# A change to a kernel

A Trainium2 kernel in raw Bass. Each change is traced through the code before it is run; then its result is given, and at the end why.

## The inputs

From the reference program:

~~~python
kernel_name = 'mk_seq_preln_d1_jaxref_r8_09df77'
_drawn_inputs = setup_inputs
def setup_inputs(seed: int=0):
    np.random.seed(seed)
    _w = jnp.asarray
    def _L0_attn_setup():
        import jax, jax.numpy as jnp
        import numpy as np
        HIDDEN = 512
        HEADS = 32
        D_K = HIDDEN // HEADS
        key = jax.random.key(seed)
        ks = jax.random.split(key, 5)
        scale = 1.0 / np.sqrt(HIDDEN)
        x = jax.random.normal(ks[0], (2, 256, HIDDEN), dtype=jnp.float32)
        w_q = jax.random.uniform(ks[1], (HIDDEN, HIDDEN), jnp.float32, -scale, scale)
        w_k = jax.random.uniform(ks[2], (HIDDEN, HIDDEN), jnp.float32, -scale, scale)
        w_v = jax.random.uniform(ks[3], (HIDDEN, HIDDEN), jnp.float32, -scale, scale)
        w_o = jax.random.uniform(ks[4], (HIDDEN, HIDDEN), jnp.float32, -scale, scale)
        return {'x': x, 'w_q': w_q, 'w_k': w_k, 'w_v': w_v, 'w_o': w_o}
    _L0_attn_in = _L0_attn_setup()
    def _L0_ffn_setup():
        import jax, jax.numpy as jnp
        import numpy as np
        import math
        SQRT7 = math.sqrt(7.0)
        EPS = 1e-05
        def int4_quant(x):
            beta = jnp.mean(jnp.abs(x), axis=-1, keepdims=True)
            x_q = jnp.clip(jnp.round(x * SQRT7 / (beta + EPS)), -8, 7)
            return x_q * (beta * SQRT7) / SQRT7
        def int8_quant(x):
            gamma = jnp.max(jnp.abs(x), axis=-1, keepdims=True)
            x_q = jnp.clip(jnp.round(x * 127.0 / (gamma + EPS)), -128, 127)
            return x_q * gamma / 127.0
        def bitlinear(x, w, scale):
            w_mean = jnp.mean(jnp.abs(w))
            w_q = jnp.clip(jnp.round(w / (w_mean + EPS)), -1.0, 1.0)
            w_eff = w_q * w_mean * scale
            return jnp.einsum('...i,oi->...o', x, w_eff)
        key = jax.random.key(seed)
        ks = jax.random.split(key, 4)
        H, I = (512, 1376)
        B, S = (2, 256)
        x = jax.random.normal(ks[0], (B, S, H), dtype=jnp.float32)
        w_gate = jax.random.uniform(ks[1], (I, H), jnp.float32, -1.0, 1.0) / np.sqrt(H)
        w_up = jax.random.uniform(ks[2], (I, H), jnp.float32, -1.0, 1.0) / np.sqrt(H)
        w_down = jax.random.uniform(ks[3], (H, I), jnp.float32, -1.0, 1.0) / np.sqrt(I)
        ones = jnp.ones((1,), jnp.float32)
        return {'x': x, 'w_gate': w_gate, 'w_up': w_up, 'w_down': w_down, 's_gate': ones, 's_up': ones, 's_down': ones}
    _L0_ffn_in = _L0_ffn_setup()
    _d = {'L0_attn_x': _L0_attn_in['x'], 'L0_attn_w_q': _L0_attn_in['w_q'], 'L0_attn_w_k': _L0_attn_in['w_k'], 'L0_attn_w_v': _L0_attn_in['w_v'], 'L0_attn_w_o': _L0_attn_in['w_o'], 'L0_ffn_w_gate': _L0_ffn_in['w_gate'], 'L0_ffn_w_up': _L0_ffn_in['w_up'], 'L0_ffn_w_down': _L0_ffn_in['w_down'], 'L0_ffn_s_gate': _L0_ffn_in['s_gate'], 'L0_ffn_s_up': _L0_ffn_in['s_up'], 'L0_ffn_s_down': _L0_ffn_in['s_down']}
    _x0 = _d['L0_attn_x']
    _d['L0_attn_x'] = jax.random.normal(jax.random.fold_in(jax.random.key(seed), 1), (2, 1024, 512), dtype=_x0.dtype)
    del _x0
    return _d
def setup_inputs(seed=0):
    import zlib
    import numpy as np
    out = dict(_drawn_inputs(seed))
    spreads = {}
    factors = {}
    for name, (base, spread) in spreads.items():
        noise = np.random.default_rng([zlib.crc32(name.encode()), seed]).standard_normal(out[name].shape)
        drawn = base * np.exp(spread * noise) if base else spread * noise
        out[name] = jnp.asarray(drawn.astype(out[name].dtype))
    for name, factor in factors.items():
        out[name] = (out[name] * factor).astype(out[name].dtype)
    return out
~~~

## The kernel

This version passes the check below. Parts that the changes do not touch are left out, as marked.

~~~python
from contextlib import ExitStack
import numpy as np
import concourse.bass as bass
from concourse import mybir
ALU = mybir.AluOpType
ACT = mybir.ActivationFunctionType
AX = mybir.AxisListType
F32 = mybir.dt.float32
BF16 = mybir.dt.bfloat16
FP16 = mybir.dt.float16
I32 = mybir.dt.int32
I16 = mybir.dt.int16
P = 128
BATCH, SEQ, HID = 2, 1024, 512
HEADS, DK = 32, 16
INTER = 1376
# ... lines 17 to 19 left out
MAGIC = 12582912.0
INT_BIAS = 16384.0
MAGIC16 = MAGIC + INT_BIAS
TOK = BATCH * SEQ
TILES = TOK // P
BT = SEQ // P
KT = HID // P
SH = P // DK
SUPERS = BATCH * HEADS // SH
SPB = HEADS // SH
GH = 4
# ... lines 31 to 37 stand in the diff
ROWS = 3 * DK
AUG = ROWS + 2
AUX_HIGH, AUX_LOW = 32768.0, 8.0
HALF_RANGE = 32768.0
# ... lines 42 to 48 stand in the diff
SUP_ITEMS = 4 * UNIT_ITEMS
JOBS_AHEAD = 6
# ... lines 51 to 57 stand in the diff
NCH = len(CHUNKS)
WCOL = KT * INTER
DCOL = IT * HID
XRING = 8
def build(nc, x, wqT, wkT, wvT, woT, wgT, wuT, wdT, s_gate, s_up, s_down, out):
    ctx = ExitStack()
    with ctx:
        def sb(name, shape, dt):
            return ctx.enter_context(nc.sbuf_tensor(name, shape, dt))
        def sem(name):
            return ctx.enter_context(nc.semaphore(name))
        parts_d = nc.dram_tensor("parts_d", [SUPERS, 2, SH, 2, DK, SEQ], FP16, kind="Internal").ap()
        att_d = nc.dram_tensor("att_d", [BATCH, 2 * DK, SH, SPB, SEQ], F32, kind="Internal").ap()
        rden_d = nc.dram_tensor("rden_d", [BATCH, SH, SPB, SEQ], F32, kind="Internal").ap()
        XV = sb("XV", [P, 4, 4096], F32)
        QK = sb("QK", [P, 2, PAIRS, 2, SEQ], FP16)
        PB = sb("PB", [P, 3, GH, HALF], F32)
# ... lines 75 to 86 left out
        ones = sb("ones", [P, P], F32)
# ... lines 88 to 105 left out
        wtot = sb("wtot", [P, 3], F32)
        wmean = sb("wmean", [P, 3], F32)
        wrec = sb("wrec", [P, 3], F32)
# ... lines 109 to 113 left out
        magic = sb("magic", [P, 1], F32)
        magic16 = sb("magic16", [P, 1], F32)
        bsum = sb("bsum", [P, 4], F32)
        bq = sb("bq", [P, 2, 3], F32)
        agu = sb("agu", [P, 2, 3], F32)
# ... lines 119 to 139 stand in the diff
        num = [XV[:, 1, :].rearrange("p (g t) -> p g t", g=SPB), XV[:, 2, :].rearrange("p (g t) -> p g t", g=SPB)]
        rdn = QK[:, :, :, :, :].rearrange("p s q h t -> p (s q h t)").bitcast(F32).rearrange(
            "p (b g t) -> p b g t", b=BATCH, g=SPB)
        den = qk32[:, :, 0:256]
        xh = XV[:, 0, 0:1024].rearrange("p (s n) -> p s n", s=2)
# ... lines 145 to 154 left out
        qiT = PB[:, 2].rearrange("p h n -> p (h n)").bitcast(BF16)[:, 0:2 * IT * P].rearrange(
            "p (s k t) -> p s k t", s=2, k=IT)
        wraw = [t[:, :, :].rearrange("p k n -> p (k n)").bitcast(F32)[:, 0:KT * HID].rearrange("p (k n) -> p k n", k=KT)
                for t in (td, tu)] + [wo[:, :, :]]
        wv = PB[:, 2].rearrange("p h n -> p (h n)").bitcast(FP16).rearrange("p (a k n) -> p a k n", a=2, k=KT)
        wpart = [wqk[:, 0], wqk[:, 1], wv]
# ... lines 161 to 169 stand in the diff
        v_psum, v_copy = sem("v_psum"), sem("v_copy")
        w_abs, w_tot, w_psum, w_fac, w_step = sem("w_abs"), sem("w_tot"), sem("w_psum"), sem("w_fac"), sem("w_step")
        w_round, w_min, w_tern = ([sem(f"{name}{w}") for w in range(3)] for name in ("w_round", "w_min", "w_tern"))
        s_psum3 = sem("s_psum3")
        job_psum, job_copy, job_split, spl_step = sem("job_psum"), sem("job_copy"), sem("job_split"), sem("spl_step")
        parts_out = [sem(f"parts_out{r}") for r in range(2)]
        k_stack, q_stack = sem("k_stack"), [sem(f"q_stack{h}") for h in range(2)]
        aux_set, aux_in = sem("aux_set"), sem("aux_in")
        wn_in, wn_sum, wn_psum, wn_tot = [sem(f"wn_in{w}") for w in range(3)], sem("wn_sum"), sem("wn_psum"), sem("wn_tot")
        wn_pow, wn_step, wn_scale, es_ready = sem("wn_pow"), sem("wn_step"), sem("wn_scale"), sem("es_ready")
        w_high, w_low, xl_ready, v_back = sem("w_high"), sem("w_low"), sem("xl_ready"), sem("v_back")
        vg_ready, vg_ones = sem("vg_ready"), sem("vg_ones")
        s_psum, s_used = sem("s_psum"), sem("s_used")
        nm_ready, nm_step, nm_parts = sem("nm_ready"), sem("nm_step"), sem("nm_parts")
        rows_psum, rows_used = sem("rows_psum"), sem("rows_used")
# ... lines 185 to 201 left out
        scal_ok, down_zero, waits_carried = sem("scal_ok"), sem("down_zero"), sem("waits_carried")
        block = ctx.enter_context(nc.Block())
        def own_wait(eng, semaphore, value):
            eng.wait_ge(semaphore, value)
            eng.sem_inc(waits_carried, 1)
# ... lines 207 to 220 left out
        def job_of(n):
# ... lines 222 to 227 stand in the diff
        def tile_bank(t):
            return t % 4 if t < BT else 6 + t % 2
        def pe_tile_transpose(pe, t):
            pe.wait_ge(xn_ready, t + 1)
            back = 4 if t < BT else 2
            if t == BT:
                pe.wait_ge(job_copy, JOBS_AHEAD)
# ... lines 235 to 241 left out
        def pe_tile_values(pe, t, k):
            if k == 0:
                if t == 0:
                    pe.wait_ge(w_low, 3)
# ... lines 246 to 251 left out
            for m, (a, b) in enumerate(PRODUCTS):
                last = nc.tensor.matmul(ps[:, 4 + t % 2, :], xparts[t // BT][:, a, k, t % BT * P:(t % BT + 1) * P],
                                        wv[:, b, k, :], start=(k == 0 and m == 0), stop=(k == KT - 1 and m == 2))
            if k == KT - 1:
# ... lines 256 to 266 stand in the diff
            nc.tensor.matmul(ps[:, NORM_BANK[w], w:w + 1], ones[:], sqsum[:, w:w + 1], start=True, stop=True)\
                .then_inc(wn_psum, 1)
        def pe_job(pe, n, m):
            sup, qk, half = job_of(n)
            k, (a, b) = m // 3, PRODUCTS[m % 3]
            if m == 0:
# ... lines 273 to 278 stand in the diff
                    pe.wait_ge(xl_ready, 4 + 4 * half)
                    if n >= 2:
                        pe.wait_ge(job_copy, n - 1)
            group = sup % SPB
# ... lines 283 to 285 left out
            if m == 3 * KT - 1:
                last.then_inc(job_psum, 1)
        def pe_scores(pe, sup, unit, k):
            qt, p, side, kh = item_of(k)
            set_, half = unit // 2, unit % 2
# ... lines 291 to 306 left out
        def pe_max_rows(pe, unit):
            pe.wait_ge(nm_parts, unit + 1)
            if unit == 0:
                pe.wait_ge(xt_copy, TILES)
                pe.wait_ge(xl_ready, TILES)
            elif unit == 1:
                pe.wait_ge(rows_used, 1)
            else:
                pe.wait_ge(os_copy, unit - 1)
            dst = ps[0:2 * GH, av_bank(unit + (1 if unit == 0 else 0)), :].bitcast(FP16)
            for qt in range(4):
                last = nc.tensor.transpose(dst[:, qt * P:(qt + 1) * P],
                                           nmb[:, qt, :, :, :].rearrange("p s a h -> p (s a h)"), identh[:])
            last.then_inc(rows_psum, 1)
        def pe_scoresT(pe, sup, step, i):
            unit, kt = step // KEYT, step % KEYT
            set_, half = unit // 2, unit % 2
            side, p = i // 2, i % 2
            n = sup * 4 * STEPS + 4 * step + i
            if kt == 0 and i == 0:
                pe.wait_ge(nm_in[half], sup * 64 + 32 * (set_ + 2))
# ... lines 328 to 334 stand in the diff
            nc.tensor.matmul(ps[:, T_BANK + n % T_BANKS, :],
                             QK[rows, sup % 2, 2 * set_ + p, 1, kt * P:(kt + 1) * P],
                             QK[rows, sup % 2, 2 * set_ + p, 0, half * HALF:(half + 1) * HALF],
                             start=True, stop=True).then_inc(st_psum, 1)
        def pe_av(pe, sup, step):
# ... lines 340 to 342 left out
            if kt == 0:
                if unit % 2 == 0:
                    pe.wait_ge(vg_ready, sup * 2 + (set_ + 1))
                if job_in(at - 1):
# ... lines 347 to 353 stand in the diff
                                        PB[:, (sup * STEPS + step) % 3, h, :], start=(kt == 0), stop=(kt == KEYT - 1))
            last.then_inc(av_done, 1)
        def pe_superunit(pe, sup, last):
            def item(step, j):
# ... lines 358 to 360 left out
            for step in range(STEPS):
# ... lines 362 to 369 stand in the diff
                pe_scoresT(pe, sup, step, 1)
# ... lines 371 to 373 left out
                elif sup > 0:
                    pe_av(pe, sup - 1, STEPS - 1)
                item(step, 3)
# ... lines 377 to 385 stand in the diff
            pe.wait_ge(att_ready, t + 1)
            if t >= 1:
                pe.wait_ge(x2_ready, t)
            for g in range(SPB):
# ... lines 390 to 392 left out
        def pe_xq_transpose(pe, t):
# ... lines 394 to 396 left out
            dst = ps[:, 1, :].bitcast(BF16)
# ... lines 398 to 411 left out
        def pe_inner_transpose(pe, t):
# ... lines 413 to 415 left out
            for k in (8, 9, 10, 0, 1, 2, 3, 4, 5, 6, 7):
                n = P if k < IT - 1 else ILAST
                dst = ps[:, 6, :].bitcast(BF16)[0:n, k * P:(k + 1) * P] if k < 8 else \
# ... lines 419 to 434 left out
        def _(pe):
# ... lines 436 to 438 left out
            pe.wait_ge(consts, 3)
# ... lines 440 to 445 left out
            for n in range(JOBS_AHEAD):
                for m in range(3 * KT):
                    pe_job(pe, n, m)
                if n == 0:
                    pe.wait_ge(xt_copy, BT)
                    pe.wait_ge(xl_ready, BT)
                    pe_norm(pe, 2)
# ... lines 453 to 459 stand in the diff
                for k in range(item, item + n):
                    pe_scores(pe, 0, k // UNIT_ITEMS, k % UNIT_ITEMS)
# ... lines 462 to 476 stand in the diff
            pe.wait_ge(s_used, SUP_ITEMS * SUPERS)
            pe.wait_ge(rows_used, UNITS)
            pe.wait_ge(wo_in, 64)
            for w in range(3):
                pe.wait_ge(w_tern[w], 4)
            pe.wait_ge(w_fac, 3)
            for p in range(-2, TILES + 1):
# ... lines 484 to 495 left out
                elif p >= 0 and tile_at(p + 2):
                    pe_attention_out(pe, p + 2)
                if tile_at(p - 1):
# ... lines 499 to 507 stand in the diff
                .then_inc(xt_copy, 1)
        def act_value_copy(act, t):
# ... lines 510 to 517 stand in the diff
        def act_job(act, n):
            act.wait_ge(job_psum, n + 1)
            if n >= 2:
                act.wait_ge(job_split, n - 1)
            nc.scalar.activation(qk32[:, n % 2, :], ps[:, job_bank(n), :], ACT.Copy,
                                 scale=1.0 / (X_SCALE * W_SCALE)).then_inc(job_copy, 1)
# ... lines 524 to 527 left out
        def act_weights(act, w, c, n):
            act.wait_ge(wn_scale, CHAIN.index(w) + 1)
# ... lines 530 to 552 stand in the diff
            at = sup * STEPS + step
# ... lines 554 to 556 left out
            nc.scalar.activation(PB[:, at % 3, 2 * (i % 2) + i // 2, :], ps[:, T_BANK + n % T_BANKS, :],
                                 ACT.Exp, scale=exp_reg).then_inc(probs, 1)
        def act_sums(act, at):
            act.wait_ge(av_done, KEYT * (at + 1))
            act.wait_ge(os_out[at % 2], 16 * (at // 2 + 1))
            nc.scalar.activation(OS[:, at % 2, :], ps[:, av_bank(at), :], ACT.Copy).then_inc(os_copy, 1)
        def act_rows(act, at):
            act.wait_ge(rows_psum, at + 1)
            act.wait_ge(nm_in[at % 2], 32 * (at // 2 + 1))
            nc.scalar.activation(nmT[:, at % 2, :], ps[0:2 * GH, av_bank(at + (1 if at == 0 else 0)), :].bitcast(FP16)[:, 0:HALF],
                                 ACT.Copy).then_inc(rows_used, 1)
        def act_superunit(act, sup, last):
            for step in range(STEPS):
# ... lines 570 to 574 left out
                if r == 0 and job_in(at - 1):
                    act_job(act, job_in(at - 1))
                if r == 1 and at > 0:
# ... lines 578 to 585 stand in the diff
            act.wait_ge(xh_ready, t + 1)
# ... lines 587 to 592 left out
        def act_xq_copy(act, t):
# ... lines 594 to 596 left out
            nc.scalar.activation(xqT[:, t % 2].rearrange("p k t -> p (k t)"), ps[:, 1, :].bitcast(I16)[:, 0:HID],
                                 ACT.Copy, bias=-INT_BIAS).then_inc(xq_copy, 1)
        def act_gate(act, t, c):
# ... lines 600 to 603 left out
            nc.scalar.activation(rel[:, n % 2, 0:width], ps[:, 2 + n % 2, 0:width], ACT.Relu,
                                 scale=agu[:, t % 2, 0:1]).then_inc(rel_ready, 1)
            act.wait_ge(rel_ready, n + 1)
            nc.scalar.activation(rel[:, n % 2, 0:width], rel[:, n % 2, 0:width], ACT.Square).then_inc(sq_ready, 1)
        def act_inner_round(act, t):
            act.wait_ge(hs_ready, t + 1)
            nc.scalar.activation(hin[:, t % 2, :], hin[:, t % 2, :], ACT.Identity, bias=magic16[:],
                                 scale=hm[:, t % 2, 2:3]).then_inc(y_ready, 1)
        def act_inner_copy(act, t):
# ... lines 613 to 621 left out
            nc.scalar.activation(qiT[:, t % 2, 0:8, :].rearrange("p k t -> p (k t)"), ps[:, 6, :].bitcast(I16),
                                 ACT.Copy, bias=-INT_BIAS).then_inc(qt_copy, 1)
        @block.scalar
        def _(act):
# ... lines 626 to 634 left out
            act_weights(act, 0, 0, 256)
            act_tile_copy(act, 6)
# ... lines 637 to 671 stand in the diff
            act.reg_load(exp_reg, expscale[0:1, 2:3].bitcast(I32))
            for sup in range(SUPERS):
                act_superunit(act, sup, sup == SUPERS - 1)
            for w in range(3):
                act.wait_ge(w_tern[w], 4)
            act.wait_ge(magic_set, 1)
            for p in range(-2, TILES + 1):
# ... lines 679 to 691 left out
                    act_abs_x(act, 1)
# ... lines 693 to 699 stand in the diff
        def dve_stats(dve, j):
            dve.wait_ge(bn_step, j * 4 + 4)
            if j > 0:
                dve.wait_ge(xn_ready, j * 4)
            for r in range(4):
                last = nc.vector.bn_aggr(bag[:, r, :], bst[:, r, :])
            last.then_inc(stats, 1)
        def dve_normalise(dve, t):
            if t % 4 == 0:
                dve.wait_ge(stats, t // 4 + 1)
                dve.wait_ge(rs_ready, t // 4 + 1)
            if t >= 4:
                dve.wait_ge(xt_psum, t - 3)
            nc.vector.tensor_scalar(xnr[:, t % 4, :], xin(t), bag[:, t % 4, 0:1], rstd[:, t % 4:t % 4 + 1],
                                    ALU.subtract, ALU.mult).then_inc(xn_ready, 1)
        def dve_tiles(dve, j):
            for r in range(4):
                dve_bn(dve, j * 4 + r)
            dve_stats(dve, j)
            for r in range(4):
                dve_normalise(dve, j * 4 + r)
        def dve_total(dve, w):
            dve.wait_ge(w_abs, 4 * w + 4)
# ... lines 723 to 729 stand in the diff
            nc.vector.tensor_tensor(wfac[:, w:w + 1], scal[:, w:w + 1], wmean[:, w:w + 1], ALU.mult)\
                .then_inc(w_step, 1)
            dve.wait_ge(w_step, 3 * w + 3)
            nc.vector.reciprocal(wrec[:, w:w + 1], wrec[:, w:w + 1]).then_inc(w_fac, 1)
        def dve_total_squares(dve, w):
            c = CHAIN.index(w)
            dve.wait_ge(wn_psum, c + 1)
            nc.vector.tensor_scalar(sqtot[:, w:w + 1], ps[:, NORM_BANK[w], w:w + 1], 1e-30, None, ALU.max).then_inc(wn_tot, 1)
# ... lines 738 to 754 left out
        def dve_v_back(dve):
            dve.wait_ge(wn_scale, 3)
            nc.vector.tensor_scalar(vback[:, 0:1], wscale[:, 2:3], X_SCALE, None, ALU.mult).then_inc(wn_step, 1)
            dve.wait_ge(wn_step, 9)
            nc.vector.reciprocal(vback[:, 1:2], vback[:, 0:1]).then_inc(v_back, 1)
        def dve_weights(dve, w, c, n, order):
            dve.wait_ge(w_high, order)
            nc.vector.scalar_tensor_tensor(out=wpart[w][:, 1, :, c:c + n], in0=wraw[w][:, :, c:c + n], scalar=wscale[:, w:w + 1],
                                           in1=wpart[w][:, 0, :, c:c + n], op0=ALU.mult, op1=ALU.subtract).then_inc(w_low, 1)
        def dve_tile_rest(dve, t):
            dve.wait_ge(xt_copy, t + 1)
            high = xparts[t // BT][:, 0, :, t % BT * P:(t % BT + 1) * P]
# ... lines 767 to 782 stand in the diff
            at = item_at(sup, unit, k)
# ... lines 784 to 787 left out
            nc.vector.tensor_reduce(mx[:, v % 2, idx, kh:kh + 1], ps[:, at % S_BANKS, :], AX.X, ALU.max).then_inc(s_used, 1)
            if k == UNIT_ITEMS - 1:
                dve.wait_ge(s_used, at + 1)
                if v >= 2:
                    dve.wait_ge(nm_parts, v - 1)
# ... lines 793 to 809 stand in the diff
        def dve_x2(dve, t):
# ... lines 811 to 813 left out
            nc.vector.tensor_tensor(xs, ps[:, 0, :], xs, ALU.add).then_inc(x2_ready, 1)
# ... lines 815 to 818 left out
        def dve_centre(dve, t):
# ... lines 820 to 823 left out
            nc.vector.tensor_scalar(xh[:, t % 2, :], xr[:, t % XRING, :], bag[:, r, 0:1], None, ALU.subtract).then_inc(xh_ready, 1)
# ... lines 825 to 880 left out
        def _(dve):
# ... lines 882 to 904 left out
            dve_tile_rest(dve, 4)
            dve_tile_rest(dve, 5)
            dve_weights(dve, 0, 0, 256, 2)
# ... lines 908 to 948 stand in the diff
            dve.wait_ge(scal_ok, 2)
            for w in range(3):
                dve.wait_ge(w_tern[w], 4)
            nc.vector.tensor_copy(gu[:, 0:2], wfac[:, 0:2]).then_inc(gu_step, 1)
            nc.vector.tensor_scalar(gu[:, 2:3], wfac[:, 1:2], -1.0, None, ALU.mult).then_inc(gu_step, 1)
# ... lines 954 to 976 left out
        def pool_split_job(pool, n):
            s = n % 2
            own_wait(pool, job_copy, n + 1)
            if n >= 2:
                own_wait(pool, parts_out[s], 32 * (n // 2))
            cast(spl[:, s, 0, :], qk32[:, s, :]).then_inc(spl_step, 1)
            own_wait(pool, spl_step, n + 1)
            nc.gpsimd.tensor_tensor(spl[:, s, 1, :], qk32[:, s, :], spl[:, s, 0, :], ALU.subtract).then_inc(job_split, 1)
        def pool_split_max(pool, sup, unit):
# ... lines 986 to 994 left out
            nc.gpsimd.tensor_scalar(high, v, 1.0 / AUX_HIGH, 0.0, ALU.mult, ALU.add).then_inc(nm_step, 1)
            own_wait(pool, nm_step, n + 1)
            nc.gpsimd.tensor_scalar(w, high, AUX_HIGH, 0.0, ALU.mult, ALU.add).then_inc(nm_step, 1)
            own_wait(pool, nm_step, n + 2)
            nc.gpsimd.tensor_tensor(w, v, w, ALU.subtract).then_inc(nm_step, 1)
            own_wait(pool, nm_step, n + 3)
            nc.gpsimd.tensor_scalar(low, w, 1.0 / AUX_LOW, 0.0, ALU.mult, ALU.add).then_inc(nm_parts, 1)
        def pool_values(pool, sup, set_, batch, group):
            if isinstance(batch, int):
                src = XV[:, 3 - batch, :].rearrange("p (k n) -> p k n", k=KEYT)
            else:
                flat = XV[:, 2:4, :].rearrange("p a n -> p (a n)")
# ... lines 1007 to 1012 stand in the diff
                if at + 1 < UNITS:
                    pool_split_max(pool, (at + 1) // 4, (at + 1) % 4)
                if job_in(at - 1):
                    pool_split_job(pool, job_in(at - 1))
# ... lines 1017 to 1029 stand in the diff
                pool.wait_ge(num_in[0], 16)
                pool.wait_ge(rdn_in[0], 64)
                for w in range(3):
                    pool.wait_ge(w_tern[w], 4)
# ... lines 1034 to 1036 left out
            if t >= 2:
                own_wait(pool, o_psum, t - 1)
            nc.gpsimd.tensor_tensor(att[:, t % 2, :, :], num[b][:, :, at:at + P], rdn[:, b, :, at:at + P], ALU.mult)\
                .then_inc(att_ready, 1)
        def pool_rstd(pool, t):
            r = t % 4
            own_wait(pool, f_stats, t + 1)
# ... lines 1044 to 1047 left out
        def _(pool):
# ... lines 1049 to 1076 left out
            def norm_root(w):
                own_wait(pool, wn_tot, CHAIN.index(w) + 1)
                g.tensor_tensor(rnorm[:, w:w + 1], sqtot[:, w:w + 1], expo[:, 0:1], ALU.pow).then_inc(wn_pow, 1)
            norm_root(1)
# ... lines 1081 to 1089 stand in the diff
            pool_values(pool, 0, 0, 0, 0)
            own_wait(pool, vg_ready, 1)
            pool_split_max(pool, 0, 0)
            own_wait(pool, v_copy, TILES)
# ... lines 1094 to 1101 left out
        def sp_parts_out(sp, n):
            sup, qk, half = job_of(n)
            sp.wait_ge(job_split, n + 1)
            for part in range(2):
                dst = parts_d[sup, qk, :, part, :, half * HALF:(half + 1) * HALF]
# ... lines 1107 to 1132 left out
        def sp_max_rows(sp, at):
            sup, unit = at // 4, at % 4
            set_, half = unit // 2, unit % 2
# ... lines 1136 to 1140 left out
        def sp_sums_out(sp, at):
            unit, batch, group = at % 4, at // 4 // SPB, at // 4 % SPB
            gl, half = unit // 2, unit % 2
            dst = att_d[batch, :, gl * GH:(gl + 1) * GH, group, half * HALF:(half + 1) * HALF]
            sp.wait_ge(os_copy, at + 1)
            sp.dma_start(dst.rearrange("x h t -> h x t"), OS[:, at % 2, :]).then_inc(os_out[at % 2], 16)
        def sp_superunit(sp, sup, last):
            for unit in range(4):
# ... lines 1149 to 1160 left out
                if last:
                    if unit == 0:
                        sp_tail_loads(sp)
                    if unit == 1:
                        sp_num_in(sp, 0)
# ... lines 1166 to 1171 stand in the diff
            sp.dma_start(den[:, b, :], att_d[b, DK, :, :, :].rearrange("h g (c t) -> (h g c) t", t=256))\
                .then_inc(den_in[b], 16)
# ... lines 1174 to 1181 left out
        def sp_num_in(sp, b):
            sp.dma_start(num[b], att_d[b, 0:DK].rearrange("x h g t -> (x h) g t")).then_inc(num_in[b], 16)
# ... lines 1184 to 1190 stand in the diff
                sp.dma_start(wo[:, g, :], woT[g * P:(g + 1) * P, :].rearrange("(h d) n -> d h n", d=DK)).then_inc(wo_in, 16)
# ... lines 1192 to 1214 stand in the diff
                sp.sem_inc(os_out[r], 16)
                sp.sem_inc(nm_in[r], 32)
# ... lines 1217 to 1225 stand in the diff
            tiles(0)
            tiles(1)
            weights(1)
            weights(0)
# ... lines 1230 to 1241 stand in the diff
            for n in (2, 3):
                sp_parts_out(sp, n)
# ... lines 1244 to 1251 stand in the diff
                sp_superunit(sp, sup, sup == SUPERS - 1)
            for r in range(2):
                sp.wait_ge(os_out[r], 32 * SUPERS + 16)
# ... lines 1255 to 1259 left out
            for t in range(TILES):
                sp.wait_ge(o_ready, t + 1)
                sp.dma_start(ot[:, t, :], outt[:, t % 2, :]).then_inc(out_done[t % 4], 16)
                if t + XRING < TILES:
                    sp.dma_start(xr[:, t % XRING, :], xt[:, t + XRING, :]).then_inc(xr_in[t % XRING], 16)
# ... lines 1265 to 1285 left out
~~~

## The check

Each version is built for the chip and then run in the instruction-level simulator with its race detector on. The run must end, and the outputs must be finite and agree with the reference within bounds. A version can fail by a data race, a semaphore race, a deadlock, NaN or inf, wrong values, a read of memory that it has not written, or a refusal by the build. The simulator fills memory that was never written with NaN and refuses most reads of bytes that still belong to an earlier tile. The race detector takes semaphore waits and drains, with what follows from them, as order. Queue order serves between TensorE's matmuls and transposes, except in the row-tile case below; on another engine it does not order a compute instruction's write after an earlier compute instruction's read, whatever the distance. It also counts as data races, when nothing orders them, two engines on one PSUM bank and 32-partition quadrant, reads included; two matmuls from different row tiles of one tiling mode into one bank and quadrant; and two Pool instructions in which different Q7 cores both read or both write the same 16 partitions, the cores being counted from each operand's start partition. A wait on an engine's compute instruction covers its earlier compute instructions. Most reads of SBUF or PSUM bytes last written under another tensor's name are refused, padding included.

## Change 1, to the kernel above

~~~diff
--- before.py
+++ after.py
@@ -31,7 +31,7 @@
 HALF = 512
 KEYT = SEQ // P
 STEPS = 4 * KEYT
-EARLY_TRANSPOSES = {8: 8, 10: 12}
+EARLY_TRANSPOSES = {4: 8, 5: 10, 6: 12, 7: 14}
 AHEAD = 16
 SIDE = 64
 PAIRS = SH // 2
@@ -42,7 +42,11 @@
 EXPONENT = 0x7F800000
 IT = (INTER + P - 1) // P
 ILAST = INTER - (IT - 1) * P
-MEAN_BANK = (3, 3, 7)
+MEAN_BANK = 7
+WEIGHT_LOADS = (13, 19, 25)
+WEIGHT_SUMS = (14, 20, 26)
+WEIGHT_MEANS = (16, 22, 28)
+WEIGHT_ROUNDS = (17, 23, 29)
 JOBS = 4 * SUPERS
 UNITS = 4 * SUPERS
 UNIT_ITEMS = 32
@@ -51,7 +55,6 @@
 S_BANKS, T_BANK, T_BANKS, AV_BANK = 3, 3, 3, 6
 X_SCALE = 1024.0
 W_SCALE = 16.0
-GATE_ORDER = (3, 2, 0, 1)
 CHAIN = (1, 0, 2)
 NORM_BANK = (7, 6, 3)
 CHUNKS = ((0, 512), (512, 512), (1024, INTER - 1024))
@@ -119,21 +122,19 @@
         hmx = sb("hmx", [P, 2, 4], F32)
         hm = sb("hm", [P, 2, 4], F32)
         def xin(t):
-            return XV[:, 3, t % 4 * HID:(t % 4 + 1) * HID] if 4 <= t < 8 else PB[:, 0, t % 4]
+            if t < 4:
+                return PB[:, 0, t]
+            if t < BT:
+                return XV[:, 3, (t - 4) * HID:(t - 3) * HID]
+            return XV[:, 2, (t - BT) * HID:(t - BT + 1) * HID]
         xnr = PB[:, 1]
-        raw_g = [QK[:, 1].rearrange("p q h t -> p (q h t)").bitcast(F32)[:, 0:INTER],
-                 QK[:, 1].rearrange("p q h t -> p (q h t)").bitcast(F32)[:, INTER:2 * INTER],
-                 XV[:, 2, WCOL - 4096:WCOL - 4096 + INTER], XV[:, 3, 2048:2048 + INTER]]
-        raw_u = XV[:, 1:3, :].rearrange("p a n -> p (a n)")[:, 0:WCOL]
         tern = [tg[:, :, :].rearrange("p k n -> p (k n)"), tu[:, :, :].rearrange("p k n -> p (k n)"),
                 td[:, :, :].rearrange("p k n -> p (k n)")]
+        QUARTERS = (INTER, INTER, DCOL // 4)
         DQ = DCOL // 4
         def raw(w, q):
-            if w == 0:
-                return raw_g[q]
-            if w == 1:
-                return raw_u[:, q * INTER:(q + 1) * INTER]
-            return XV[:, (0, 3)[q // 2], (q % 2) * DQ:(q % 2 + 1) * DQ]
+            n = QUARTERS[w]
+            return XV[:, (0, 3)[q // 2], q % 2 * n:(q % 2 + 1) * n]
         def ternq(w, q):
             n = (WCOL, WCOL, DCOL)[w] // 4
             return tern[w][:, q * n:(q + 1) * n]
@@ -161,9 +162,9 @@
         xparts = [XV[:, b, :].bitcast(FP16).rearrange("p (a k t) -> p a k t", a=2, k=KT) for b in range(BATCH)]
         crow = OS[0:1, :, :].bitcast(FP16).rearrange("p r n -> p (r n)").rearrange("p (r n) -> p r n", r=2)
         ps = ctx.enter_context(nc.psum_tensor("ps", [P, 8, 512], F32))
-        x_in = [sem(f"x_in{r}") for r in range(8)]
+        x_in = [sem(f"x_in{r}") for r in range(TILES)]
         s_in, wo_in = sem("s_in"), sem("wo_in")
-        raw_in = [sem(f"raw_in{w}") for w in range(3)]
+        raw_in = [[sem(f"raw_in{w}_{h}") for h in range(2)] for w in range(3)]
         consts, ident_ok, id_zero = sem("consts"), sem("ident_ok"), sem("id_zero")
         bn_step, stats, var_ok, rs_ready = sem("bn_step"), sem("stats"), sem("var_ok"), sem("rs_ready")
         xn_ready, xt_psum, xt_copy = sem("xn_ready"), sem("xt_psum"), sem("xt_copy")
@@ -222,6 +223,9 @@
             return n // 4, 1 - n % 4 // 2, n % 2
         def job_bank(n):
             return AV_BANK + (n + 1) % 2
+        def job_pieces(unit, r):
+            cuts = (0, 0, 0, 0, 3, 6, 8, 10, 12) if unit in WEIGHT_MEANS else (0, 0, 0, 2, 4, 6, 8, 10, 12)
+            return range(cuts[r], cuts[r + 1])
         def job_in(unit):
             n = unit + JOBS_AHEAD
             return n if 0 <= unit and n < JOBS else None
@@ -256,11 +260,8 @@
                 last.then_inc(v_psum, 1)
         def pe_mean(pe, w):
             pe.wait_ge(w_tot, w + 1)
-            if w == 0:
-                pe.wait_ge(wn_tot, 3)
-            elif w == 1:
-                pe.wait_ge(w_fac, 1)
-            nc.tensor.matmul(ps[:, MEAN_BANK[w], 8 * w:8 * w + 1], ones[:], wtot[:, w:w + 1], start=True, stop=True)\
+            pe.wait_ge(rows_used, WEIGHT_MEANS[w] + 2)
+            nc.tensor.matmul(ps[:, MEAN_BANK, 8 * w:8 * w + 1], ones[:], wtot[:, w:w + 1], start=True, stop=True)\
                 .then_inc(w_psum, 1)
         def pe_norm(pe, w):
             pe.wait_ge(wn_sum, CHAIN.index(w) + 1)
@@ -273,6 +274,8 @@
                 if n >= JOBS_AHEAD:
                     pe.wait_ge(rows_used, n - JOBS_AHEAD + 2)
                     pe.wait_ge(w_low, 5)
+                    if n - JOBS_AHEAD in WEIGHT_MEANS:
+                        pe.wait_ge(w_step, 3 * WEIGHT_MEANS.index(n - JOBS_AHEAD) + 1)
                 else:
                     pe.wait_ge(w_low, 2 - qk)
                     pe.wait_ge(xt_copy, 4 + 4 * half)
@@ -328,7 +331,6 @@
                 if sup == 0 and unit == 0:
                     pe.wait_ge(aux_in, 128)
                     pe.wait_ge(v_copy, TILES)
-                    pe.wait_ge(w_fac, 2)
             if n >= T_BANKS:
                 pe.wait_ge(probs, n - T_BANKS + 1)
             rows = slice(side * SIDE, side * SIDE + AUG)
@@ -347,7 +349,7 @@
                     pe.wait_ge(job_copy, job_in(at - 1) + 1)
                 if at > 0:
                     pe.wait_ge(rows_used, at + 1)
-                if at == UNITS - 1:
+                if at == WEIGHT_MEANS[2] + 1:
                     pe.wait_ge(w_fac, 3)
             for h in range(GH):
                 last = nc.tensor.matmul(ps[32 * h:32 * h + 32, av_bank(at), :], Vg[:, set_, kt, h, :],
@@ -362,8 +364,8 @@
                 at, r = sup * 4 + step // KEYT, step % KEYT
                 item(step, 0)
                 pe_scoresT(pe, sup, step, 0)
-                if job_in(at) and r >= 2:
-                    for m in range(2 * r - 4, 2 * r - 2):
+                if job_in(at):
+                    for m in job_pieces(at, r):
                         pe_job(pe, job_in(at), m)
                 item(step, 1)
                 item(step, 2)
@@ -377,9 +379,8 @@
                 pe_scoresT(pe, sup, step, 3)
                 if r == 1 and at + 1 < UNITS:
                     pe_max_rows(pe, at + 1)
-                if last and step == 20:
-                    pe.wait_ge(rows_used, UNITS)
-                    pe_mean(pe, 2)
+                if r == 2 and at in WEIGHT_MEANS:
+                    pe_mean(pe, WEIGHT_MEANS.index(at))
             if last:
                 pe_av(pe, sup, STEPS - 1)
         def pe_attention_out(pe, t):
@@ -453,7 +454,6 @@
                 if n == 3:
                     pe.wait_ge(s_in, 48)
                     nc.tensor.matmul(ps[:, 4, 0:3], ones[0:1, :], srow[:], start=True, stop=True).then_inc(s_psum3, 1)
-            pe_mean(pe, 0)
             pe.wait_ge(ident_ok, 3)
             item = 0
             def items(n):
@@ -462,15 +462,14 @@
                 return item + n
             for t in range(TILES):
                 if t in EARLY_TRANSPOSES:
-                    for n in range(4):
+                    for n in range(2):
                         pe_tile_transpose(pe, EARLY_TRANSPOSES[t] + n)
                 for k in range(KT):
                     pe_tile_values(pe, t, k)
-                    item = items(1)
-                    if item == 44:
-                        pe_max_rows(pe, 0)
-                if t == 4:
-                    pe_mean(pe, 1)
+                    if k % 2 == 1:
+                        item = items(2)
+                        if item == 44:
+                            pe_max_rows(pe, 0)
             for sup in range(SUPERS):
                 pe_superunit(pe, sup, sup == SUPERS - 1)
             pe.wait_ge(os_copy, UNITS)
@@ -499,9 +498,6 @@
                     pe_down(pe, p - 1)
         def act_tile_copy(act, t):
             b = t // BT
-            if t == BT:
-                act.wait_ge(w_tern[0], 4)
-                act.wait_ge(w_tern[1], 4)
             act.wait_ge(xt_psum, t + 1)
             nc.scalar.activation(xparts[b][:, 0, :, t % BT * P:(t % BT + 1) * P],
                                  ps[:, tile_bank(t), :].rearrange("p (k t) -> p k t", k=KT), ACT.Copy, scale=X_SCALE)\
@@ -510,8 +506,6 @@
             act.wait_ge(v_psum, t + 1)
             if t == 0:
                 act.wait_ge(v_back, 1)
-            if t == 4:
-                act.wait_ge(w_tern[0], 1)
             nc.scalar.activation(XV[:, 3 - t // BT, t % BT * HID:(t % BT + 1) * HID], ps[:, 4 + t % 2, :], ACT.Copy,
                                  scale=vback[:, 1:2])\
                 .then_inc(v_copy, 1)
@@ -530,23 +524,13 @@
             act.wait_ge(wn_sum, CHAIN.index(w) + 1)
             nc.scalar.activation(wpart[w][:, 0, :, c:c + n], wraw[w][:, :, c:c + n], ACT.Copy, scale=wscale[:, w:w + 1])\
                 .then_inc(w_high, 1)
-        def wsum_first(w, q):
-            return q == (GATE_ORDER[0] if w == 0 else 0)
         def act_abs(act, w, q):
-            if w == 1 and q == 0:
-                act.wait_ge(w_low, 4)
-            if wsum_first(w, q):
-                act.wait_ge(raw_in[w], 16 * (4, 1, 5)[w])
-                if w == 2:
-                    act.wait_ge(down_zero, 1)
+            act.wait_ge(raw_in[w][q // 2], 48 if (w, q // 2) == (2, 1) else 32)
+            if w > 0 and q == 0:
+                act.wait_ge(w_low, 5)
+            if w == 2 and q == 3:
+                act.wait_ge(down_zero, 1)
             nc.scalar.activation(ternq(w, q), raw(w, q), ACT.Abs, accum_out=wsum[:, w, q:q + 1]).then_inc(w_abs, 1)
-        def act_round(act, w, q):
-            if wsum_first(w, q):
-                act.wait_ge(consts, 3)
-                act.wait_ge(w_fac, w + 1)
-            act.wait_ge(w_abs, 4 * w + 4)
-            nc.scalar.activation(raw(w, q), raw(w, q), ACT.Identity, bias=magic[:], scale=wrec[:, w:w + 1])\
-                .then_inc(w_round[w], 1)
         exp_reg = nc.scalar.alloc_register("exp_reg")
         def act_exp(act, sup, step, i):
             n = sup * 4 * STEPS + 4 * step + i
@@ -578,8 +562,10 @@
                     act_sums(act, at - 1)
                 act_exp(act, sup, step, 2)
                 act_exp(act, sup, step, 3)
-                if last and step in (12, 14, 16, 18):
-                    act_abs(act, 2, (step - 12) // 2)
+                if r in (3, 6):
+                    for w in range(3):
+                        if at - WEIGHT_SUMS[w] in (0, 1):
+                            act_abs(act, w, 2 * (at - WEIGHT_SUMS[w]) + r // 6)
             if last:
                 act_sums(act, UNITS - 1)
         def act_abs_x(act, t):
@@ -637,35 +623,19 @@
             act_tile_copy(act, 7)
             act_squares(act, 2)
             act_job(act, 0)
-            act_abs(act, 0, GATE_ORDER[0])
             act_job(act, 1)
-            act_abs(act, 0, GATE_ORDER[1])
+            act_weights(act, 2, 0, HID)
             act_job(act, 2)
-            act_abs(act, 0, GATE_ORDER[2])
-            act_weights(act, 2, 0, HID)
             act_job(act, 3)
-            act_abs(act, 0, GATE_ORDER[3])
+            act_weights(act, 1, 256, 256)
             act_job(act, 4)
-            act_weights(act, 1, 256, 256)
             act_job(act, 5)
-            act_round(act, 0, GATE_ORDER[0])
-            act_round(act, 0, GATE_ORDER[1])
+            act_weights(act, 0, 256, 256)
             for t in range(TILES):
                 if t in EARLY_TRANSPOSES:
-                    for n in range(4):
+                    for n in range(2):
                         act_tile_copy(act, EARLY_TRANSPOSES[t] + n)
                 act_value_copy(act, t)
-                if t == 0:
-                    act_round(act, 0, GATE_ORDER[2])
-                    act_round(act, 0, GATE_ORDER[3])
-                if t in (1, 2):
-                    act_abs(act, 1, 2 * t - 2)
-                    act_abs(act, 1, 2 * t - 1)
-                if t in (4, 5):
-                    act_round(act, 1, 2 * t - 8)
-                    act_round(act, 1, 2 * t - 7)
-                if t == 7:
-                    act_weights(act, 0, 256, 256)
                 if t == 11:
                     act_rows(act, 0)
             act.wait_ge(es_ready, 1)
@@ -693,7 +663,7 @@
                 elif p >= 0 and tile_at(p + 2):
                     act_abs_x(act, p + 2)
         def dve_bn(dve, t):
-            dve.wait_ge(x_in[t % 8], t // 8 * 16 + 16)
+            dve.wait_ge(x_in[t], 16)
             if t >= 4:
                 dve.wait_ge(stats, t // 4)
             nc.vector.bn_stats(bst[:, t % 4, :], xin(t)).then_inc(bn_step, 1)
@@ -723,7 +693,7 @@
             nc.vector.reduce_sum(wtot[:, w:w + 1], wsum[:, w, :], AX.X).then_inc(w_tot, 1)
         def dve_factor(dve, w):
             dve.wait_ge(w_psum, w + 1)
-            nc.vector.tensor_scalar(wmean[:, w:w + 1], ps[:, MEAN_BANK[w], 8 * w:8 * w + 1], 1.0 / (INTER * HID), None, ALU.mult)\
+            nc.vector.tensor_scalar(wmean[:, w:w + 1], ps[:, MEAN_BANK, 8 * w:8 * w + 1], 1.0 / (INTER * HID), None, ALU.mult)\
                 .then_inc(w_step, 1)
             dve.wait_ge(w_step, 3 * w + 1)
             nc.vector.tensor_scalar(wrec[:, w:w + 1], wmean[:, w:w + 1], Q_EPS, None, ALU.add).then_inc(w_step, 1)
@@ -767,16 +737,6 @@
             nc.vector.scalar_tensor_tensor(out=xparts[t // BT][:, 1, :, t % BT * P:(t % BT + 1) * P],
                                            in0=ps[:, tile_bank(t), :].rearrange("p (k t) -> p k t", k=KT), scalar=X_SCALE,
                                            in1=high, op0=ALU.mult, op1=ALU.subtract).then_inc(xl_ready, 1)
-        def dve_round(dve, w, q):
-            if q == 0:
-                dve.wait_ge(w_fac, w + 1)
-            dve.wait_ge(w_abs, 4 * w + q + 1)
-            nc.vector.tensor_scalar(raw(w, q), raw(w, q), wrec[:, w:w + 1], MAGIC, ALU.mult, ALU.add).then_inc(w_round[w], 1)
-        def dve_ternary(dve, w, q, order):
-            dve.wait_ge(w_round[w], order + 1)
-            nc.vector.tensor_scalar(ternq(w, q), raw(w, q), MAGIC, 1.0, ALU.subtract, ALU.min).then_inc(w_min[w], 1)
-            dve.wait_ge(w_min[w], order + 1)
-            nc.vector.tensor_scalar(ternq(w, q), ternq(w, q), -1.0, None, ALU.max).then_inc(w_tern[w], 1)
         def dve_max(dve, sup, unit, k):
             qt, p, side, kh = item_of(k)
             idx = qt * 4 + side * 2 + p
@@ -793,17 +753,17 @@
                 nc.vector.tensor_reduce(nm[:, v % 2, :], mx[:, v % 2, :, :], AX.X, ALU.max, negate=True).then_inc(nm_ready, 1)
         def dve_superunit(dve, sup, last):
             for step in range(STEPS):
+                at, r = sup * 4 + step // KEYT, step % KEYT
+                if at in WEIGHT_MEANS:
+                    if r == 0:
+                        dve_total(dve, WEIGHT_MEANS.index(at))
+                    if r == 3:
+                        dve_factor(dve, WEIGHT_MEANS.index(at))
                 for a, u, k in step_items(step):
                     if not (last and a):
                         dve_max(dve, sup + a, u, k)
-                if last and step == 8:
+                if last and step == 16:
                     dve_reciprocal(dve, 0)
-                if last and step == 20:
-                    dve_total(dve, 2)
-                    dve_factor(dve, 2)
-                if last and step in (23, 25, 27, 29):
-                    dve_round(dve, 2, (step - 23) // 2)
-                    dve_ternary(dve, 2, (step - 23) // 2, (step - 23) // 2)
         def dve_reciprocal(dve, b):
             dve.wait_ge(den_in[b], 16)
             nc.vector.reciprocal(den[:, b, :], den[:, b, :]).then_inc(den_rec, 1)
@@ -908,41 +868,35 @@
             dve_tile_rest(dve, 6)
             dve_tile_rest(dve, 7)
             dve_total_squares(dve, 2)
+            for t in range(8, 12):
+                dve_bn(dve, t)
+            dve_stats(dve, 2)
             dve_scales(dve, 2)
             dve_exp_scale(dve)
             dve_v_back(dve)
-            dve_tiles(dve, 2)
             dve_weights(dve, 2, 0, HID, 3)
             dve.wait_ge(s_psum3, 1)
             nc.vector.tensor_copy(scal[:], ps[:, 4, 0:3]).then_inc(scal_ok, 1)
             dve.wait_ge(scal_ok, 1)
-            dve_total(dve, 0)
-            dve_factor(dve, 0)
+            for t in range(12, 16):
+                dve_bn(dve, t)
             dve_weights(dve, 1, 256, 256, 4)
-            dve_ternary(dve, 0, GATE_ORDER[0], 0)
-            dve_ternary(dve, 0, GATE_ORDER[1], 1)
             for k in range(4 * AHEAD):
                 dve_max(dve, 0, k // UNIT_ITEMS, k % UNIT_ITEMS)
                 if k in (1, 3):
-                    dve_ternary(dve, 0, GATE_ORDER[2 + k // 2], 2 + k // 2)
-                if 5 <= k < 9:
-                    dve_bn(dve, k + 7)
-                if k == 9:
+                    dve_normalise(dve, 7 + k)
+                    dve_normalise(dve, 8 + k)
+                if k == 3:
                     dve_stats(dve, 3)
-                if k == 17:
-                    dve_total(dve, 1)
-                    dve_factor(dve, 1)
-                if k in (21, 23, 25, 27):
-                    dve_ternary(dve, 1, (k - 21) // 2, (k - 21) // 2)
-                if k == 31:
-                    for t in range(8, 12):
-                        dve_tile_rest(dve, t)
+                if k in (15, 19, 23, 27):
+                    t = 8 + (k - 15) // 2
+                    dve_tile_rest(dve, t)
+                    dve_tile_rest(dve, t + 1)
+                    if t < 12:
                         dve_normalise(dve, t + 4)
+                        dve_normalise(dve, t + 5)
                 if k == 33:
                     dve_weights(dve, 0, 256, 256, 5)
-                if k == 39:
-                    for t in range(12, 16):
-                        dve_tile_rest(dve, t)
             for sup in range(SUPERS):
                 dve_superunit(dve, sup, sup == SUPERS - 1)
             nc.vector.tensor_scalar(wfd[:], wfac[:, 2:3], 1.0 / 127.0, None, ALU.mult).then_inc(scal_ok, 1)
@@ -1007,6 +961,15 @@
                 src = flat[:, bass.ds((1 - batch) * 4096, 4096)].rearrange("p (k n) -> p k n", k=KEYT)
             src = src[:, :, bass.ds(group * P + set_ * 64, 64)].rearrange("p k (h d) -> p k h d", h=GH)
             nc.gpsimd.tensor_copy(Vg[:, set_, :, :, 0:DK], src).then_inc(vg_ready, 1)
+        def pool_ternary(pool, w, q):
+            if q == 0:
+                own_wait(pool, w_fac, w + 1)
+            own_wait(pool, w_abs, 4 * w + 4)
+            nc.gpsimd.tensor_scalar(raw(w, q), raw(w, q), wrec[:, w:w + 1], MAGIC, ALU.mult, ALU.add).then_inc(w_round[w], 1)
+            own_wait(pool, w_round[w], q + 1)
+            nc.gpsimd.tensor_scalar(ternq(w, q), raw(w, q), MAGIC, 1.0, ALU.subtract, ALU.min).then_inc(w_min[w], 1)
+            own_wait(pool, w_min[w], q + 1)
+            nc.gpsimd.tensor_scalar(ternq(w, q), ternq(w, q), -1.0, 1.0, ALU.max, ALU.mult).then_inc(w_tern[w], 1)
         def pool_superunit(pool, sup, batch, group, nbatch, ngroup, last):
             for step in range(0, STEPS, KEYT):
                 at = sup * 4 + step // KEYT
@@ -1017,13 +980,16 @@
                 if step == 0:
                     own_wait(pool, av_done, sup * STEPS)
                     pool_values(pool, sup, 1, batch, group)
-                    if last:
-                        own_wait(pool, vg_ready, 2 * SUPERS)
-                        nc.gpsimd.memset(XV[ILAST:P, 3, 2 * DQ - HID:2 * DQ], 0.0).then_inc(down_zero, 1)
-                        pool.wait_ge(down_zero, 1)
                 if step == 2 * KEYT and not last:
                     own_wait(pool, av_done, sup * STEPS + 16)
                     pool_values(pool, sup + 1, 0, nbatch, ngroup)
+                for w in range(3):
+                    if at - WEIGHT_ROUNDS[w] in (0, 1):
+                        for q in range(2 * (at - WEIGHT_ROUNDS[w]), 2 * (at - WEIGHT_ROUNDS[w]) + 2):
+                            pool_ternary(pool, w, q)
+                if at == WEIGHT_ROUNDS[1] + 1:
+                    own_wait(pool, w_tern[1], 4)
+                    nc.gpsimd.memset(XV[ILAST:P, 3, 2 * DQ - HID:2 * DQ], 0.0).then_inc(down_zero, 1)
         def pool_att(pool, t):
             b, at = t // BT, t % BT * P
             if t == 0:
@@ -1081,9 +1047,11 @@
             norm_root(0)
             pool_split_job(pool, 0)
             norm_root(2)
-            for job in range(1, JOBS_AHEAD):
+            for job in (1, 2, 3):
                 pool_split_job(pool, job)
             rstds(2)
+            pool_split_job(pool, 4)
+            pool_split_job(pool, 5)
             rstds(3)
             own_wait(pool, vg_ones, 1)
             own_wait(pool, v_copy, BT)
@@ -1166,6 +1134,9 @@
                         sp_rden_out(sp, 0)
                     if unit == 2:
                         sp_rdn_in(sp, 0)
+                for w in range(3):
+                    if at - WEIGHT_LOADS[w] in (0, 1):
+                        sp_weight_half(sp, w, at - WEIGHT_LOADS[w])
             if last:
                 sp_sums_out(sp, UNITS - 1)
         def sp_den_in(sp, b):
@@ -1184,7 +1155,6 @@
         def sp_tail_loads(sp):
             sp.wait_ge(job_split, 4 * SUPERS)
             sp.wait_ge(vg_ready, 2 * SUPERS)
-            sp_down_loads(sp)
             for t in range(XRING):
                 sp.dma_start(xr[:, t, :], x[t * P:(t + 1) * P, :]).then_inc(xr_in[t], 16)
             for g in range(SPB):
@@ -1192,23 +1162,35 @@
             for r in range(2):
                 sp.wait_ge(os_out[r], 32 * SPB + 16)
             sp_den_in(sp, 0)
-        def sp_down_loads(sp):
+        def sp_weight_half(sp, w, h):
+            if w == 0:
+                if h == 0:
+                    sp.wait_ge(job_psum, 4 * SPB)
+                else:
+                    sp.wait_ge(vg_ready, 2 * SPB)
+            else:
+                sp.wait_ge(w_tern[w - 1], 2 * h + 2)
+            if w < 2:
+                for q in (2 * h, 2 * h + 1):
+                    sp.dma_start(raw(w, q), (wgT, wuT)[w][q * P:(q + 1) * P, :]).then_inc(raw_in[w][h], 16)
+                return
             w = wdT[0:(IT - 1) * P, :].rearrange("(k p) n -> p k n", p=P)
             half = 2 * DQ
-            for s, c0 in ((0, 0), (3, half)):
-                k0, off = c0 // HID, c0 % HID
-                dst, src_k, c = XV[:, s, 0:half], k0, 0
-                if off:
-                    sp.dma_start(dst[:, 0:HID - off], w[:, k0, off:HID]).then_inc(raw_in[2], 16)
-                    c, src_k = HID - off, k0 + 1
-                n = min((half - c) // HID, IT - 1 - src_k)
-                sp.dma_start(dst[:, c:c + n * HID].rearrange("p (k n) -> p k n", n=HID), w[:, src_k:src_k + n, :])\
-                    .then_inc(raw_in[2], 16)
-                c, src_k = c + n * HID, src_k + n
-                if src_k < IT - 1:
-                    sp.dma_start(dst[:, c:half], w[:, src_k, 0:half - c]).then_inc(raw_in[2], 16)
-                else:
-                    sp.dma_start(dst[0:ILAST, c:half], wdT[(IT - 1) * P:, :]).then_inc(raw_in[2], 16)
+            s, c0 = ((0, 0), (3, half))[h]
+            landed = raw_in[2][h]
+            k0, off = c0 // HID, c0 % HID
+            dst, src_k, c = XV[:, s, 0:half], k0, 0
+            if off:
+                sp.dma_start(dst[:, 0:HID - off], w[:, k0, off:HID]).then_inc(landed, 16)
+                c, src_k = HID - off, k0 + 1
+            n = min((half - c) // HID, IT - 1 - src_k)
+            sp.dma_start(dst[:, c:c + n * HID].rearrange("p (k n) -> p k n", n=HID), w[:, src_k:src_k + n, :])\
+                .then_inc(landed, 16)
+            c, src_k = c + n * HID, src_k + n
+            if src_k < IT - 1:
+                sp.dma_start(dst[:, c:half], w[:, src_k, 0:half - c]).then_inc(landed, 16)
+            else:
+                sp.dma_start(dst[0:ILAST, c:half], wdT[(IT - 1) * P:, :]).then_inc(landed, 16)
         @block.sync
         def _(sp):
             for r in range(2):
@@ -1217,9 +1199,7 @@
             xt = x.rearrange("(t p) n -> p t n", p=P)
             def tiles(j):
                 for t in range(4 * j, 4 * j + 4):
-                    if j > 1:
-                        sp.wait_ge(xn_ready, (t - 7 if j == 2 else t - 3))
-                    sp.dma_start(xin(t), xt[:, t, :]).then_inc(x_in[t % 8], 16)
+                    sp.dma_start(xin(t), xt[:, t, :]).then_inc(x_in[t], 16)
             def weights(w):
                 src = (wqT, wkT, wvT)[w]
                 sp.dma_start(wraw[w], src.rearrange("(k p) n -> p k n", p=P)).then_inc(wn_in[w], 16)
@@ -1230,12 +1210,9 @@
             weights(2)
             for n, s in enumerate((s_gate, s_up, s_down)):
                 sp.dma_start(srow[0:1, n:n + 1], s.rearrange("(a n) -> a n", a=1)).then_inc(s_in, 16)
-            for q in GATE_ORDER:
-                sp.dma_start(raw_g[q], wgT[q * P:(q + 1) * P, :]).then_inc(raw_in[0], 16)
-            sp.dma_start(raw_u.rearrange("p (k n) -> p k n", k=KT), wuT.rearrange("(k p) n -> p k n", p=P))\
-                .then_inc(raw_in[1], 16)
+            tiles(2)
+            tiles(3)
             sp_aux_rows(sp, 0)
-            tiles(2)
             for n in range(2):
                 sp_parts_out(sp, n)
             sp_stack_k(sp, 0)
@@ -1244,8 +1221,6 @@
                 sp_stack_q(sp, 0, n - 2)
             sp_parts_out(sp, 4)
             sp_parts_out(sp, 5)
-            tiles(3)
-            sp.wait_ge(w_tern[0], 4)
             sp_aux_rows(sp, 1)
             sp_max_rows(sp, 0)
             for sup in range(SUPERS):
~~~

### Trace

**Step 1. The hunks in order.**
- `EARLY_TRANSPOSES`: tiles 8..15 transposed in pairs at t=4..7, banks 6, 7.
- `MEAN_BANK = 7`; unit schedules `WEIGHT_LOADS/SUMS/MEANS/ROUNDS`; `GATE_ORDER` gone.
- `xin`: tiles 8..15 in `XV[:,2]`. `raw(w,q)`: all weights in `XV[:,0]`, `XV[:,3]`.
- `x_in` 16 semaphores, `raw_in` 3×2.
- `job_pieces`; `pe_mean` waits `rows_used`; `pe_job` waits `w_step`; `w_fac` waits dropped or moved; `pe_mean` at r=2.
- PE prologue: items in pairs.
- ACT: `w_tern` waits dropped, `act_abs` moved into superunits, `act_round` gone, prologue reordered.
- DVE: `x_in[t]`; rounding removed; total and factor in superunits; `dve_reciprocal(0)` at step 16; prologue reordered.
- Pool: `pool_ternary`, `down_zero` memset moved, `rstds(2)` earlier.
- SP: `sp_weight_half`, `tiles(2)`, `tiles(3)` early and unguarded, `w_tern[0]` wait dropped.

**Step 2. Constants.** SUPERS=8, SPB=4, UNITS=32, JOBS=32, IT=11, ILAST=96, DQ=1408. `raw` reaches column 2752 (w<2) or 2816, inside 4096. `av_bank` is left out; `job_bank(at+6)=6+(at+1)%2` with the `job_copy` wait in `pe_av` fits `av_bank(at)=6+at%2`, since job `at+5` uses 6+at%2.

**Step 3. `XV[:,2]`: inputs, then values.** SP writes tiles 8..15 into a region with no earlier user now. `act_value_copy(t)` for t≥8 writes `XV[:,2,(t-8)*512..]`, exactly `xin(t)`. Is the read by `dve_normalise(t)` finished? Chain: `xn_ready` t+1, transpose t, later `pe_tile_values(t)` on PE, `v_psum` t+1. `dve_bn(t)` is earlier on DVE and covered. Ordered.

**Step 4. `bst`, `bag`, `xnr`.** `dve_bn(8..11)` waits `stats` 2, `dve_stats(2)` waits `xn_ready` 8, `dve_bn(12..15)` waits `stats` 3. k=1 normalises 8, 9; k=3 normalises 10, 11, then `dve_stats(3)` waits `xn_ready` 12 before overwriting `bag`. k=15: rest 8, 9, normalise 12, 13; k=19: rest 10, 11, normalise 14, 15; k=23: 12, 13; k=27: 14, 15. Increments stay in tile order. `xnr` slot reuse is held by `xt_psum, t - 3`. The body of `rstds` is left out.

**Step 5. Prologue deadlock?** PE issues items 4t..4t+3 during tile t, so transposes 8, 9 come after item 15, 10, 11 after 19, 12, 13 after 23, 14, 15 after 27. DVE at k=15 needs item 15 (issued), then `xt_copy` 9, 10: ACT copies them at t=4 after value copy 3. Transpose 10 needs bank 6 freed by rest 8, done at k=15. Normalise 14, 15 at k=19 wait `xt_psum` 11, 12; transposes 10, 11 follow item 19 and need only k≤15. Items 16, 17 need `s_used` near 14, 15, available. Pool: `rstds(2)` needs `stats` 3, which DVE gives before `dve_scales(2)`, after `norm_root(2)` is already issued. `rstds(3)` needs `stats` 4 at k=3, which needs `rs_ready` 3, earlier on Pool. `item` steps by 2 and hits 44 at t=10, after all transposes. `act_weights(0,256)` is fifth, matching `w_high` order 5. No cycle appears.

**Step 6. Banks 6, 7 in the prologue.** Transpose 8 waits `job_copy` 6, which follows norm reads through ACT's `wn_scale` waits. `pe_max_rows(0)` waits `xt_copy` and `xl_ready` 16. The old bank 3 means are gone, so the dropped `w_fac, 2` guards nothing. Closed.

**Step 7. Weight loads over live data.** w=0, h=0 at unit 13 writes `XV[:,0]` = `xparts[0]`. `job_psum` 16 covers jobs 0..15, all of batch 0, and earlier value matmuls. Job 15 runs in unit 9. h=1 at unit 14 writes `XV[:,3]`, batch 0 values. `vg_ready` counts: prologue 1, sup s step 0 gives 2s+2, so 8 is sup 3 set 1, the last batch 0 read, at unit 12; the ninth copy reads `XV[:,2]`. For w≥1, `w_tern[w-1]` 2h+2 covers the Pool and, through `w_abs`, ACT reads of that half; w=0 rounds at units 17, 18, loads at 19, 20. Each half has its own semaphore: 32, and for w=2 h=0 two DMAs (5×512, then 256 columns), h=1 three (256, 4×512, 96 rows): 48. Matches `act_abs`.

**Step 8. The memset.** It writes `XV[96:128,3,2304:2816]` at unit 24 after `w_tern[1]` 4, which covers reads of `raw(1,3)` (1376..2752). The DMA at unit 26 writes rows 0:96 of those columns and columns below 2304: disjoint. ACT waits `down_zero` for q=3; Pool follows through `w_abs` 12. Neighbours: before it sits the `own_wait`. After it comes `pool_split_max(25)`, whose opening waits are left out; the old `pool.wait_ge(down_zero, 1)` is gone. The memset's core 0 writes partitions 96..111, while core 6 writes them in `pool_split_max`. That function's first wait is by naming `nm_ready` 26, raised during unit 24 independently of the memset. If the detector's rule counts the same partitions regardless of bytes, this pair races; the passing code guarded it with a wait right after the memset, which suggests need.

**Step 9. Testing step 8.** Order could come from ACT's `down_zero` wait, but that is at unit 27, r=6. `pool_split_max(25)`, `pool_split_job(30)` and `pool_split_max(26)` run long before. Their printed waits (`nm_step`, `job_copy`, `parts_out`, `spl_step`) are on later Pool instructions or other engines: `nm_step` n+1 covers the memset, but only after the first `tensor_scalar` writing `high` on 128 partitions has been issued. That first write is unordered with the memset in the printed lines. In the old code the wait may have served `pool_split_max` identically, since no later Pool read of those bytes existed (rounding was on DVE, which followed ACT). That leaves this rule as the only visible purpose of the removed wait.

**Step 10. Mean matmul, bank 7.** At units 16, 22, 28 (even), bank 7 holds the rows for at+1; `rows_used` at+2 covers that read, and `os_copy` at covers the sums of at-1. Job at+6 starts at r=3 and waits `w_step` 3w+1. For unit 28 no job exists; `pe_av(29)` waits `w_fac` 3. `dve_total` at r=0 needs `w_abs` from units 14, 15; `dve_factor` at r=3 needs the matmul at r=2. Cuts sum to 12 pieces. Closed.

**Step 11. `ternq` over `wraw`.** `act_abs` w=1, 2 overwrite `tu`, `td`, guarded by `w_low` 5. `pool_ternary` chains its three instructions by `own_wait`; all operands are SBUF, 128 partitions.

**Step 12. Tail.** `num[0]` is `XV[:,1]`, after `job_split` 32. `xh` follows `w_tern` waits; SP lines 1255..1259 are left out. Moving the reciprocal to step 16: `sp_rden_out(0)` in unit 1 of the last superunit waits on it, by lines left out. DVE runs no maxima beyond unit 31's, which end by about step 16, so `sp_max_rows` for unit 31 may sit before or after; `nm_ready` 32 precedes step 16's reciprocal on DVE. No cycle is visible.

**Step 13. Weighing.** Counts, deadlock chains and banks close. The open item is the offset-partition Pool memset at unit 24 with its trailing wait removed, unordered against the next 128-partition Pool write. The forecast is a data race under the Q7-core rule, with a pass possible if the rule needs overlapping bytes.

Verdict before the run: it fails with a data race (chance of passing: 30 in 100).

### Result

The version failed with a data race.

~~~text
RaceCondition: Serialization hazard (Pool instruction with Q7 core 0 writing SBUF partitions 96-111 then Pool instruction with Q7 core 6 writing SBUF partitions 96-111): the earlier instruction is Pool instruction #232 and engine Pool is only synchronized with Pool instructions through #231 when the current instruction issues; two Q7 cores both reading, or both writing, the same 16 SBUF partitions at the same time can corrupt data and hang the Pool engine (seen on trn2 hardware). Make the Pool engine wait for the earlier instruction's completion before it issues the current one.
Earlier instruction:
I-14883 :  PL Memset out=[dt.float32@XV_set+1587456:[[16384, 32], [1, 512]]] mode=Const constant=0  update:S[down_zero]++1
Current instruction:
I-14888 :  PL TensorScalarPtr out=[dt.float16@nmb_set:[[32, 128], [4, 8], [1, 2]]] in=[dt.float32@nm_set:[[32, 128], [1, 16]], 0.000030517578125, 0] op0=AluOpType.mult reverse0=False op1=AluOpType.add reverse1=False apply_transpose=False is_tensor_scalar_addr=False is_scalar_tensor_tensor=False is_tensor_tensor_scan=False negate_second_output=False  update:S[nm_step]++1
~~~

## Trying a fix

Step 8 found this fault. Pool instruction #232 is the `down_zero` memset, core 0 on partitions 96-111; the first `tensor_scalar` of `pool_split_max` writes `nmb` there with core 6. That next call is for unit 26, not 25. The removed `pool.wait_ge(down_zero, 1)` must follow the moved memset.

~~~diff
--- before.py
+++ after.py
@@ -991,4 +991,5 @@
                     own_wait(pool, w_tern[1], 4)
                     nc.gpsimd.memset(XV[ILAST:P, 3, 2 * DQ - HID:2 * DQ], 0.0).then_inc(down_zero, 1)
+                    pool.wait_ge(down_zero, 1)
         def pool_att(pool, t):
             b, at = t // BT, t % BT * P
~~~

The wait holds every later Pool instruction until the memset has completed, so core 6 can no longer write partitions 96-111 beside core 0. The memset depends only on `w_tern[1]` reaching 4, raised earlier on Pool itself, so no deadlock cycle arises. `down_zero` is raised once, and the `act_abs` wait is unaffected. The remaining risk is a second fault hidden behind this one, in the moved weight loads, bank 7 means or left-out tail waits. Chance of passing: 82 in 100.

The patched version passed the check.

The patched version passed, so the simulator bears out that the missing wait alone raised this message; it was not run on a chip. The patch cures the fault: the Pool engine now waits for the memset before its next instruction. It gives up only the overlap of that memset with later Pool work. The memset stays in unit 24 and every other part of the change is kept.

## Why change 1 failed

The rule that decides the case comes from the check: two Pool instructions in which different Q7 cores both write the same 16 partitions must be ordered, whatever the bytes. The memset starts at `ILAST` = 1376 − 10·128, not at partition 0, which is why its cores are numbered differently from those of a full-width write. In the passing kernel the wait stood directly after the memset in the last superunit.

A chip would likely be harmed. The Trainium skill's GPSIMD Engine Reference says consecutive Pool instructions are no barrier between cores, and the message says corruption and hangs were seen on trn2. No chip run was made.

The trace in hindsight. Step 8 found the pair, and step 9 tied it to the removed wait. Both misnumber the follower: in "After it comes `pool_split_max(25)`", the call for 25 precedes the memset in unit 24. The guessed "`nm_ready` 26" would then likely be 27. Step 12's "maxima beyond unit 31's, which end by about step 16" fits the 64-item lead but rests on the left-out `step_items`. Steps 2, 4 and 8 also rested on left-out lines. The message settles step 13's doubt: `XV` and `nmb` share no bytes. The pass of the patched version supports steps 5, 7, 10 and 12 in the simulator.

To carry over. When a Pool instruction whose operand starts at a partition other than 0 is moved, check that the waits on its completion move with it, or that another wait gives the same order. Without a wait or an explicit drain between them, a following full-width Pool write conflicts on those partitions, if that operand is written too, even when it writes another tensor. The same holds for two reads, and for any two start partitions that put different cores on the same 16 partitions.
